# A change to a kernel

A Trainium2 kernel in Tile. Each change is traced through the code before it is run; then its result is given, and at the end why.

## The inputs

The reference program's inputs, by name, type and shape:

~~~text
x: float32 [4, 1024, 256]
ctx_1024: float32 [4, 77, 256]
_lenS2: int32 [4]
L0_attn_ln_w: float32 [256]
L0_attn_ln_b: float32 [256]
L0_attn_Wq: float32 [256, 256]
L0_attn_Wk: float32 [256, 256]
L0_attn_Wv: float32 [256, 512]
L0_attn_conv_q: float32 [256, 4]
L0_attn_conv_k: float32 [256, 4]
L0_attn_conv_v: float32 [512, 4]
L0_attn_Wb: float32 [256, 4]
L0_attn_Wa: float32 [256, 4]
L0_attn_A_log: float32 [4]
L0_attn_dt_bias: float32 [4]
L0_attn_Wg: float32 [256, 512]
L0_attn_norm_w: float32 [128]
L0_attn_Wo: float32 [512, 256]
L0_xattn_Wq: float32 [256, 1024]
L0_xattn_Wk: float32 [256, 1024]
L0_xattn_Wv: float32 [256, 1024]
L0_xattn_Wo: float32 [1024, 256]
L0_xattn_q_norm_w: float32 [64]
L0_xattn_k_norm_w: float32 [64]
L0_ffn_router_w: float32 [8, 256]
L0_ffn_gate_w: float32 [8, 256, 512]
L0_ffn_gate_b: float32 [8, 512]
L0_ffn_up_w: float32 [8, 256, 512]
L0_ffn_up_b: float32 [8, 512]
L0_ffn_down_w: float32 [8, 512, 256]
L0_ffn_down_b: float32 [8, 256]
~~~

## The kernel

This version passes the check below. Parts that the changes do not touch are left out, as marked.

~~~python
# ... lines 1 to 4 stand in the diff
from concourse import mybir
from concourse._compat import with_exitstack
F32 = mybir.dt.float32
I32 = mybir.dt.int32
AF = mybir.ActivationFunctionType
ALU = mybir.AluOpType
AX = mybir.AxisListType
PSUM = bass.MemoryType.PSUM
P = 128
B, T, D = 4, 1024, 256
NS = T // P
KC = D // P
H, HK, HV = 4, 64, 128
DV = H * HV
NCH = (2 * D + DV) // P
NQK = 2 * D // P
KCONV = 4
HALO = KCONV - 1
XH, XD, SC = 16, 64, 77
XC = XH * XD // P
# ... lines 25 to 31 stand in the diff
EW = 2 * KC * FF + FC * D
B_G, B_U, B_D = 0, NE * FF, 2 * NE * FF
C_LNW, C_LNB = 0, KC
C_CONV = 2 * KC
C_XQ = C_CONV + NCH * KCONV
C_XK = C_XQ + 1
C_GB = C_XK + 1
C_UB = C_GB + NE * FC
# ... lines 40 to 68 stand in the diff
    narrow[:, N_HEAD : N_HEAD + 2] = k // XD == np.arange(2)
# ... lines 70 to 76 stand in the diff
    nc = tc.nc
    mm = nc.tensor.matmul
    def bc(ap, shape):
        return ap.to_broadcast(shape)
    const = ctx.enter_context(tc.tile_pool(name="const", bufs=1))
    keep = ctx.enter_context(tc.tile_pool(name="keep", bufs=1))
    ps_pool = ctx.enter_context(tc.tile_pool(name="ps", bufs=8, space=PSUM))
    def bank(name):
        return ps_pool.tile([P, 512], F32, tag="bank", name=name)
    sq = const.tile([P, NSQ, P], F32, name="sq")
    nc.sync.dma_start(out=sq, in_=a["consts"])
    nw = const.tile([P, NNARROW], F32, name="nw")
    nc.sync.dma_start(out=nw, in_=a["narrow"])
    cols = const.tile([P, NCOLS], F32, name="cols")
    nc.sync.dma_start(out=cols, in_=a["cols"])
    rows = const.tile([P, NROWS], F32, name="rows")
    nc.sync.dma_start(out=rows, in_=a["rows"])
    ident, le, gt, nge, ones = (sq[:, n, :] for n in (K_ID, K_LE, K_GT, K_NGE, K_ONE))
    rw = const.tile([P, KC, NE], F32, name="rw")
# ... lines 96 to 101 stand in the diff
        nc.sync.dma_start(out=xt, in_=a["x"][:, i * P : (i + 1) * P, :].rearrange("b p d -> p b d"))
        xs.append(xt)
    xg = tc.dram_tile([NROW, D], F32, name="xg")
    yg = tc.dram_tile([NT * P, D], F32, name="yg")
    bd = tc.dram_tile([2 * NE * FC, P], F32, name="bd")
    pbr = bank("pbr")
    nc.tensor.transpose(pbr[0 : 2 * NE * FC, 0:P], cols[:, C_GB:NCOLS], ident)
    br = const.tile([2 * NE * FC, P], F32, name="br")
    nc.vector.tensor_copy(br, pbr[0 : 2 * NE * FC, 0:P])
# ... lines 111 to 119 stand in the diff
    def rsqrt(pool, src, n, eps, scale, name):
        r = pool.tile([P, n], F32, tag=name, name=name, bufs=4)
        nc.vector.tensor_scalar(r, src, scale, eps, ALU.mult, ALU.add)
        nc.gpsimd.tensor_tensor(r, r, nhalf[:, :n], ALU.pow)
        return r
    def layernorm(pool, dst, src, name):
        st = pool.tile([P, 6], F32, tag=f"st{name}", name=f"st{name}", bufs=4)
        mv = pool.tile([P, 2], F32, tag=f"mv{name}", name=f"mv{name}", bufs=4)
        nc.vector.bn_stats(st, src)
        nc.vector.bn_aggr(mv, st)
        r = rsqrt(pool, mv[:, 1:2], 1, EPS, 1.0, f"rs{name}")
        nc.vector.tensor_scalar(dst, src, mv[:, 0:1], r, ALU.subtract, ALU.mult)
    def interleave(*gens):
        gens = list(gens)
        while gens:
            for g in list(gens):
                if next(g, gens) is gens:
                    gens.remove(g)
# ... lines 138 to 144 stand in the diff
    off = 0
    for name, n in (("L0_attn_Wq", D), ("L0_attn_Wk", D), ("L0_attn_Wv", DV)):
        nc.scalar.dma_start(
            out=wqkv[:, :, off : off + n], in_=a[name].rearrange("(c p) n -> p c n", p=P)
        )
        off += n
    nc.scalar.dma_start(out=wba, in_=a["wba"].rearrange("(c p) n -> p c n", p=P))
    wg = wp.tile([P, KC, DV], F32, name="wg")
# ... lines 153 to 170 stand in the diff
            layernorm(slab, n, xs[i][:, b, :], "a")
            nrm.append(n)
        for c in range(KC):
            pt = bank("pt")
            for b in range(B):
                nc.tensor.transpose(
                    pt[:, b * P : (b + 1) * P], nrm[b][:, c * P : (c + 1) * P], ident
# ... lines 178 to 185 stand in the diff
                ALU.add,
            )
        pb = bank("pb")
        pba = pb[:, 0 : B * 2 * H].rearrange("p (b n) -> p b n", b=B)
        for b in range(B):
# ... lines 191 to 197 stand in the diff
                )
        yield
        def small(name):
            return slab.tile([P, B, H], F32, tag=name, name=name)
        beta, za, u, s, s2, p, g = (small(n) for n in ("beta", "za", "u", "s", "s2", "p", "g"))
        nc.scalar.activation(beta, pba[:, :, 0:H], AF.Exp, scale=-1.0)
        nc.vector.tensor_tensor(
            za,
            pba[:, :, H : 2 * H],
            bc(rows[:, R_DT : R_DT + H].unsqueeze(1), [P, B, H]),
            ALU.add,
        )
        nc.vector.tensor_scalar_add(beta, beta, 1.0)
        nc.vector.reciprocal(beta, beta)
        nc.vector.scalar_tensor_tensor(u, za, -1.0, za, ALU.mult, ALU.max)
        nc.scalar.activation(u, u, AF.Exp, scale=-1.0)
        nc.vector.tensor_scalar_add(s, u, 2.0)
        nc.vector.reciprocal(s, s)
# ... lines 216 to 223 left out
        nc.vector.tensor_tensor(g, g, bc(nega.unsqueeze(1), [P, B, H]), ALU.mult)
        nc.vector.tensor_scalar_max(g, g, -1e30)
        pd = bank("pd")
        for n, m in enumerate((le, gt, ones)):
            mm(
                pd[:, n * B * H : (n + 1) * B * H],
                lhsT=m,
                rhs=g.rearrange("p b h -> p (b h)"),
                start=True,
                stop=True,
            )
# ... lines 235 to 493 stand in the diff
        osq = work("sqr", [P, H, HV], bufs=3)
# ... lines 495 to 568 stand in the diff
    kbd = xk.tile([P, XC, B, 2 * SC], F32, name="kbd")
    nc.gpsimd.memset(kbd, 0.0)
    vs = xk.tile([SC, B, XH * XD], F32, name="vs")
    ctx_scope = ExitStack()
    cp = ctx_scope.enter_context(tc.tile_pool(name="cp", bufs=2))
    cx = cp.tile([SC, B, D], F32, name="cx", bufs=1)
    nc.sync.dma_start(out=cx, in_=a["ctx_1024"].rearrange("b s d -> s b d"))
    leni = cp.tile([P, B], I32, name="leni", bufs=1)
# ... lines 577 to 580 left out
    nc.vector.tensor_scalar(alive, lens[:SC], nw[:SC, N_PART : N_PART + 1], None, ALU.is_gt)
    bias = xk.tile([P, B, SC], F32, name="bias")
    for b in range(B):
        nc.vector.tensor_scalar(
            bias[:, b, :], nw[:, N_POS : N_POS + SC], lens[:, b : b + 1], -1e9, ALU.is_ge, ALU.mult
        )
    wqk = xk.tile([P, 1], F32, name="wqk")
    nc.vector.tensor_tensor(wqk, cols[:, C_XQ : C_XQ + 1], cols[:, C_XK : C_XK + 1], ALU.mult)
    cT = cp.tile([P, KC, B * SC], F32, name="cT", bufs=1)
    for c in range(KC):
        pt = bank("pc")
        for b in range(B):
            nc.tensor.transpose(
                pt[:, b * SC : (b + 1) * SC], cx[:, b, c * P : (c + 1) * P], ident[:SC, :SC]
            )
        nc.vector.tensor_copy(cT[:, c, :], pt[:, 0 : B * SC])
    def context(b):
        def projected(w, j):
            ps = bank("pkv")
            for kc in range(KC):
                mm(
                    ps[:SC, :],
                    lhsT=cT[:, kc, b * SC : (b + 1) * SC],
                    rhs=w[:, kc, j * 512 : (j + 1) * 512],
                    start=kc == 0,
                    stop=kc == KC - 1,
                )
            return ps[:SC, :]
        for j in range(2):
            pv = projected(xwv, j)
            yield
            nc.scalar.copy(vs[:, b, j * 512 : (j + 1) * 512], pv)
        for j in range(2):
            pk = projected(xwk, j)
            yield
            pk3 = pk.rearrange("p (h d) -> p h d", d=XD)
            ksq = cp.tile([SC, XH // 2, XD], F32, tag="ksq", name="ksq")
            nc.scalar.activation(ksq, pk3, AF.Square)
            ks = cp.tile([SC, XH // 2], F32, tag="ks", name="ks")
            nc.vector.tensor_reduce(ks, ksq, AX.X, ALU.add)
            kr = cp.tile([SC, XH // 2], F32, tag="kr", name="kr")
            nc.vector.tensor_scalar(kr, ks, 1.0 / XD, EPS, ALU.mult, ALU.add)
            nc.gpsimd.tensor_tensor(kr, kr, nhalf[:SC, : XH // 2], ALU.pow)
            nc.gpsimd.tensor_scalar_mul(kr, kr, alive[:, b : b + 1])
            kn = cp.tile([SC, XH // 2, XD], F32, tag="kn", name="kn", bufs=4)
            nc.vector.tensor_tensor(kn, pk3, bc(kr.unsqueeze(2), [SC, XH // 2, XD]), ALU.mult)
            yield
            pt = bank("pkt")
            for c in range(4):
                nc.tensor.transpose(
                    pt[:, c * SC : (c + 1) * SC],
                    kn[:, 2 * c : 2 * c + 2, :].rearrange("p h d -> p (h d)"),
                    ident[:SC, :SC],
                )
            yield
            for q in range(2):
                r = slice(q * XD, (q + 1) * XD)
                nc.vector.tensor_scalar_mul(
                    kbd[r, 4 * j : 4 * j + 4, b, q * SC : (q + 1) * SC],
                    pt[r, 0 : 4 * SC].rearrange("p (c s) -> p c s", s=SC),
                    wqk[r],
                )
    interleave(*(context(b) for b in range(B)))
    ctx_scope.close()
    xkv_scope.close()
    xq = x_scope.enter_context(tc.tile_pool(name="xq", bufs=2))
    def queries(i, t):
        xT = xp.tile([P, KC, B * P], F32, tag="xT", name="xT", bufs=1)
        for c in range(KC):
            pt = bank("pxt")
            for b in range(B):
                nc.tensor.transpose(
                    pt[:, b * P : (b + 1) * P], xs[i][:, b, c * P : (c + 1) * P], ident
                )
            yield
            nc.scalar.copy(xT[:, c, :], pt)
        t["qT"] = qT = xq.tile([P, XC, B * P], F32, tag="qT", name="qT")
        pss = bank("pss")
        for c in range(XC):
            pp = bank("pq")
            for kc in range(KC):
                mm(
                    pp,
                    lhsT=xwq[:, kc, c * P : (c + 1) * P],
                    rhs=xT[:, kc, :],
                    start=kc == 0,
                    stop=kc == KC - 1,
                )
            yield
            nc.scalar.copy(qT[:, c, :], pp)
            qsq = xp.tile([P, B * P], F32, tag="qsq", name="qsq")
            nc.scalar.activation(qsq, pp, AF.Square)
            yield
            for b in range(B):
                mm(
                    pss[:, b * XH + 2 * c : b * XH + 2 * c + 2],
                    lhsT=qsq[:, b * P : (b + 1) * P],
                    rhs=nw[:, N_HEAD : N_HEAD + 2],
# ... lines 679 to 681 left out
        ss = xp.tile([P, B, XH], F32, tag="qss", name="qss")
        nc.vector.tensor_copy(ss.rearrange("p b h -> p (b h)"), pss[:, 0 : B * XH])
        t["ss"] = ss
    def attend(i, b, t):
        rq = rsqrt(xp, t["ss"][:, b, :], XH, XD * EPS, 1.0, "rq")
        sc = xq.tile([P, XH, SC], F32, tag="sc", name="sc", bufs=4)
        for c0, n in ((0, 3), (3, 3), (6, 2)):
            ps = bank("psc")
            for c in range(c0, c0 + n):
                mm(
                    ps[:, (c - c0) * 2 * SC : (c - c0 + 1) * 2 * SC],
# ... lines 693 to 697 left out
            yield
            nc.vector.tensor_tensor(
                sc[:, 2 * c0 : 2 * (c0 + n), :],
                ps[:, 0 : n * 2 * SC].rearrange("p (h s) -> p h s", s=SC),
                bc(rq[:, 2 * c0 : 2 * (c0 + n)].unsqueeze(2), [P, 2 * n, SC]),
                ALU.mult,
            )
        nc.gpsimd.tensor_tensor(sc, sc, bc(bias[:, b : b + 1, :], [P, XH, SC]), ALU.add)
        yield
        top = xp.tile([P, XH], F32, tag="top", name="top", bufs=4)
        nc.vector.tensor_reduce(top, sc, AX.X, ALU.max)
        nc.vector.tensor_tensor(sc, sc, bc(top.unsqueeze(2), [P, XH, SC]), ALU.subtract)
        nc.scalar.activation(sc, sc, AF.Exp)
        yield
        den = xp.tile([P, XH], F32, tag="den", name="den", bufs=4)
        nc.vector.tensor_reduce(den, sc, AX.X, ALU.add)
        nc.vector.reciprocal(den, den)
        nc.gpsimd.tensor_tensor(sc, sc, bc(den.unsqueeze(2), [P, XH, SC]), ALU.mult)
        yield
        oT = xp.tile([P, XC, P], F32, tag="oT", name="oT", bufs=4)
        for g in range(4):
            pt = bank("pat")
            for h in range(4):
                nc.tensor.transpose(pt[:SC, h * P : (h + 1) * P], sc[:, 4 * g + h, :], ident)
            yield
            aT = xp.tile([SC, 4, P], F32, tag="aT", name="aT", bufs=3)
            if g % 2:
                nc.scalar.copy(aT.rearrange("p h t -> p (h t)"), pt[:SC, :])
            else:
                nc.vector.tensor_copy(aT.rearrange("p h t -> p (h t)"), pt[:SC, :])
            po = bank("pav")
            for h in range(4):
                r = slice((h % 2) * XD, (h % 2 + 1) * XD)
                mm(
                    po[r, (h // 2) * P : (h // 2 + 1) * P],
                    lhsT=vs[:, b, (4 * g + h) * XD : (4 * g + h + 1) * XD],
# ... lines 734 to 737 left out
            yield
            nc.scalar.copy(oT[:, 2 * g : 2 * g + 2, :].rearrange("p c t -> p (c t)"), po[:, 0 : 2 * P])
        px = bank("pxo")
        for c in range(XC):
            mm(px[:, 0:D], lhsT=oT[:, c, :], rhs=xwo[:, c, :], start=c == 0, stop=c == XC - 1)
        yield
        x2 = xp.tile([P, D], F32, tag="x2", name="x2")
        nc.vector.tensor_tensor(x2, xs[i][:, b, :], px[:, 0:D], ALU.add)
        layernorm(xp, xs[i][:, b, :], x2, "c")
    t = [{} for _ in range(NS)]
    interleave(queries(0, t[0]))
    for i in range(NS):
        ahead = [queries(i + 1, t[i + 1])] if i + 1 < NS else []
        interleave(*ahead, *(attend(i, b, t[i]) for b in range(B)))
    x_scope.close()
    xw_scope.close()
    ek = ctx.enter_context(tc.tile_pool(name="ek", bufs=1))
    r_scope = ExitStack()
    rp = r_scope.enter_context(tc.tile_pool(name="rp", bufs=1, side="right"))
    wall = ek.tile([P, NE * EW], F32, name="wall")
    for e in range(NE):
        for off, n, w in ((0, "gate_w", FF), (KC * FF, "up_w", FF), (2 * KC * FF, "down_w", D)):
# ... lines 760 to 764 left out
    ball = ek.tile([P, B_D + NE * D], F32, name="ball")
    nc.scalar.dma_start(out=ball[:, 0:B_D].rearrange("p (n c) -> p n c", c=P), in_=bc(bd.rearrange("(o n) c -> o n c", o=1), [P, 2 * NE * FC, P]))
    nc.scalar.dma_start(out=ball[:, B_D:], in_=bc(a["L0_ffn_down_b"].rearrange("(o e) d -> o (e d)", o=1), [P, NE * D]))
    def tiles():
        def t(name, shape, dt=F32):
            return rp.tile(shape, dt, name=name)
        full = t("full", [P, NE, T * B // P])
        nt, upto = t("nt", [P, NE]), t("upto", [P, NE])
        steps = nw[:, N_STEP : N_STEP + T * B // P].unsqueeze(1)
        count = t("count", [P, NE])
        nc.vector.tensor_tensor(count, free, nw[:, N_FREE : N_FREE + NE], ALU.subtract)
        nc.vector.tensor_tensor(
            full, bc(count.unsqueeze(2), [P, NE, T * B // P]), bc(steps, [P, NE, T * B // P]), ALU.is_gt
        )
        nc.vector.tensor_reduce(nt, full, AX.X, ALU.add)
        sq8 = t("sq8", [P, NE, NE])
        lt = nw[:, N_LT : N_LT + NE * NE].rearrange("p (e j) -> p e j", e=NE)
        nc.vector.tensor_tensor(sq8, bc(nt.unsqueeze(1), [P, NE, NE]), lt, ALU.mult)
        nc.vector.tensor_reduce(upto, sq8, AX.X, ALU.add)
        nc.vector.tensor_tensor(upto, upto, nt, ALU.add)
        past = t("past", [P, NT, NE])
        number = bc(nw[:, N_STEP : N_STEP + NT].unsqueeze(2), [P, NT, NE])
# ... lines 787 to 789 left out
        ex_, row = t("tex", [P, NT]), t("trow", [P, NT])
# ... lines 791 to 816 left out
    at = ek.tile([P, NS, B, 2], F32, name="at")
# ... lines 818 to 820 left out
    def route(i):
        xT = rp.tile([P, KC, B * P], F32, tag="xT", name="xT3")
        for c in range(KC):
            pt = bank("pet")
# ... lines 825 to 829 left out
        pr = bank("pr")
# ... lines 831 to 840 left out
        pw = rp.tile([P, B, NE], F32, tag="pw", name="pw")
# ... lines 842 to 850 left out
        big, same = (rp.tile([P, B, NE, NE], F32, tag=n, name=n) for n in ("big", "same"))
# ... lines 852 to 872 left out
        both = sel[:, 2].rearrange("p b e -> p (b e)")
# ... lines 874 to 915 left out
    ep = ctx.enter_context(tc.tile_pool(name="ep", bufs=2))
    SP, PE, DVE = (mybir.EngineType.SP, mybir.EngineType.PE, mybir.EngineType.DVE)
# ... lines 918 to 926 left out
    def turned(j):
        t = st[j]
        pt = bank("pmx")
# ... lines 930 to 933 left out
    def hidden(j):
# ... lines 935 to 939 left out
        pg, pu = bank("pgt"), bank("pup")
        for ps, off in ((pg, 0), (pu, KC * FF)):
# ... lines 942 to 949 left out
        sg = ep.tile([P, FF], F32, tag="sg", name="sge", bufs=2)
# ... lines 951 to 955 left out
    def turn_h(j):
        t = st[j]
        pt = bank("pmh")
# ... lines 959 to 978 left out
        for step, ahead in ((fetch, 3), (hidden, 0), (turn_h, -1), (turned, 1), (down, -1)):
# ... lines 980 to 1016 left out
def _laid_out(inputs):
# ... lines 1018 to 1021 left out
    cols = np.concatenate(
        [
# ... lines 1024 to 1026 left out
            np.tile(g["L0_xattn_q_norm_w"], P // XD).reshape(P, 1),
            np.tile(g["L0_xattn_k_norm_w"], P // XD).reshape(P, 1),
# ... lines 1029 to 1033 left out
    row = np.concatenate([g["L0_attn_A_log"], g["L0_attn_dt_bias"], g["L0_attn_norm_w"]])
    arrays = {k: g[k] for k in _WHOLE}
    arrays["cols"] = cols
    arrays["rows"] = np.tile(row[None, :], (P, 1))
# ... lines 1038 to 1056 left out
~~~

## The check

Each version is built for the chip and then run in the instruction-level simulator with its race detector on. The run must end, and the outputs must be finite and agree with the reference within bounds. A version can fail by a data race, a semaphore race, a deadlock, NaN or inf, wrong values, a read of memory that it has not written, or a refusal by the build. The simulator fills memory that was never written with NaN and refuses most reads of bytes that still belong to an earlier tile. Tile gives a tile its slot at its first write; tiles of one tag take their slots in the order in which the code first writes them, while other ready work may be reordered; a deadlock over slots is found when the kernel is built.

## Change 1, to the kernel above

~~~diff
--- before.py
+++ after.py
@@ -1,4 +1,5 @@
 from contextlib import ExitStack
+from itertools import chain
 import numpy as np
 import concourse.bass as bass
 import concourse.tile as tile
@@ -25,7 +26,8 @@
 NE, FF = 8, 512
 FC = FF // P
 EPS = 1e-5
-LEVELS = (2, 4, 8, 16, 32, 64)
+Q = 32
+NQ = P // Q
 NT = (2 * B * T + NE * (P - 1)) // P
 STRIDE = B * T
 NROW = NE * STRIDE + NE * P
@@ -40,29 +42,23 @@
 NCOLS = C_UB + NE * FC
 R_ALOG, R_DT, R_NW = 0, H, 2 * H
 NROWS = 2 * H + HV
-K_ID, K_LE, K_GT, K_NGE, K_ONE, K_M1, K_M1T = range(7)
-K_LEV = 7
-NSQ = K_LEV + len(LEVELS)
+K_ID, K_LE, K_GT, K_NGE, K_ONE = range(5)
+NSQ = 5
 N_POS, N_PART, N_HEAD = 0, SC, SC + 1
 N_LT = N_HEAD + 2
 N_FREE = N_LT + NE * NE
 N_STEP = N_FREE + NE
-NNARROW = N_STEP + max(NT, B * T // P)
+N_UNIT = N_STEP + max(NT, B * T // P)
+NNARROW = N_UNIT + Q * Q // 2
 def _consts():
     k = np.arange(P)[:, None]
     c = np.arange(P)[None, :]
-    def level(m):
-        return (k // m == c // m + 1) & ((c // m) % 2 == 0)
     sq = np.zeros((NSQ, P, P), np.float32)
     sq[K_ID] = k == c
     sq[K_LE] = k <= c
     sq[K_GT] = k > c
     sq[K_NGE] = -1.0 * (c >= k)
     sq[K_ONE] = 1.0
-    sq[K_M1] = level(1)
-    sq[K_M1T] = level(1).T
-    for n, m in enumerate(LEVELS):
-        sq[K_LEV + n] = level(m)
     narrow = np.zeros((P, NNARROW), np.float32)
     narrow[:, N_POS : N_POS + SC] = np.arange(SC)
     narrow[:, N_PART] = np.arange(P)
@@ -70,7 +66,10 @@
     e = np.arange(NE)
     narrow[:, N_LT : N_LT + NE * NE] = (e[None, :] < e[:, None]).reshape(-1)
     narrow[:, N_FREE : N_FREE + NE] = e * STRIDE - 1
-    narrow[:, N_STEP:] = np.arange(NNARROW - N_STEP) * P
+    narrow[:, N_STEP:N_UNIT] = np.arange(N_UNIT - N_STEP) * P
+    unit = np.eye(Q, dtype=np.float32).reshape(Q // 2, 2, Q)
+    narrow[: P // 2, N_UNIT:] = unit[:, 0].reshape(-1)
+    narrow[P // 2 :, N_UNIT:] = unit[:, 1].reshape(-1)
     return np.ascontiguousarray(sq.transpose(1, 0, 2)), narrow
 @with_exitstack
 def kernel_body(ctx: ExitStack, tc: tile.TileContext, a: dict, out: bass.AP):
@@ -96,6 +95,8 @@
     nc.scalar.dma_start(out=rw, in_=a["rwT"].rearrange("(c p) e -> p c e", p=P))
     nhalf = const.tile([P, XH], F32, name="nhalf")
     nc.gpsimd.memset(nhalf, -0.5)
+    phalf = const.tile([P, B], F32, name="phalf")
+    nc.gpsimd.memset(phalf, 0.5)
     xs = []
     for i in range(NS):
         xt = keep.tile([P, B, D], F32, tag=f"xs{i}", name=f"xs{i}")
@@ -111,9 +112,16 @@
     nc.sync.dma_start(out=bd, in_=br)
     zero = const.tile([P, 1, D], F32, name="zero")
     nc.gpsimd.memset(zero, 0.0)
+    ab = tc.dram_tile([2 * NQ * B * H, Q * Q], F32, name="ab")
+    ub = tc.dram_tile([2 * B * P, H * P], F32, name="ub")
+    for j in range(2):
+        nc.scalar.dma_start(
+            out=ub[j * B * P : (j + 1) * B * P, :].rearrange("(p r) (c d) -> p (r c) d", p=P, d=D),
+            in_=bc(zero, [P, B * H * P // D, D]),
+        )
     def clear(i):
         n = NROW // NS
-        nc.sync.dma_start(
+        nc.scalar.dma_start(
             out=xg[i * n : (i + 1) * n, :].rearrange("(p r) d -> p r d", p=P),
             in_=bc(zero, [P, n // P, D]),
         )
@@ -138,7 +146,7 @@
     scan_scope, proj_scope = ExitStack(), ExitStack()
     wp = scan_scope.enter_context(tc.tile_pool(name="dw", bufs=1))
     wk = scan_scope.enter_context(tc.tile_pool(name="dwk", bufs=2))
-    slab = scan_scope.enter_context(tc.tile_pool(name="dslab", bufs=3))
+    slab = scan_scope.enter_context(tc.tile_pool(name="dslab", bufs=2))
     pj = proj_scope.enter_context(tc.tile_pool(name="pj", bufs=1, side="right"))
     wqkv = pj.tile([P, KC, NCH * P], F32, name="wqkv")
     wba = pj.tile([P, KC, 2 * H], F32, name="wba")
@@ -153,18 +161,50 @@
     nc.scalar.dma_start(out=wg, in_=a["L0_attn_Wg"].rearrange("(c p) n -> p c n", p=P))
     wo = wp.tile([P, H, D], F32, name="wo")
     nc.scalar.dma_start(out=wo, in_=a["L0_attn_Wo"].rearrange("(h p) n -> p h n", p=P))
+    pnw = bank("pnw")
+    nc.tensor.transpose(pnw[:, 0:P], rows[:, R_NW : R_NW + HV], ident)
+    nwc = wp.tile([P, 1], F32, name="nwc")
+    nc.vector.tensor_scalar_mul(nwc, pnw[:, 0:1], HV**0.5)
+    nc.vector.tensor_scalar_mul(
+        wo.rearrange("p h n -> p (h n)"), wo.rearrange("p h n -> p (h n)"), nwc
+    )
     nega = pj.tile([P, H], F32, name="nega")
     nc.scalar.activation(nega, rows[:, R_ALOG : R_ALOG + H], AF.Exp)
     nc.vector.tensor_scalar(nega, nega, 1e30, -1.0, ALU.min, ALU.mult)
     state = []
     for b in range(B):
-        s = wp.tile([P, 2, 2 * HV], F32, tag=f"state{b}", name=f"state{b}")
+        s = wp.tile([P, 2, HV], F32, tag=f"state{b}", name=f"state{b}")
         nc.gpsimd.memset(s, 0.0)
         state.append(s)
-    halo = pj.tile([P, NCH, B, HALO], F32, name="halo")
-    nc.gpsimd.memset(halo, 0.0)
+    before = []
+    def convolve(dst, c, nT):
+        w0 = C_CONV + c * KCONV
+        for j in range(2):
+            pp = bank("pp")
+            for kc in range(KC):
+                mm(
+                    pp[:, 0 : 2 * (HALO + P)],
+                    lhsT=wqkv[:, kc, c * P : (c + 1) * P],
+                    rhs=nT[:, kc, 2 * j : 2 * j + 2, :].rearrange("p b t -> p (b t)"),
+                    start=kc == 0,
+                    stop=kc == KC - 1,
+                )
+            yield
+            pre = pp[:, 0 : 2 * (HALO + P)].rearrange("p (b t) -> p b t", b=2)
+            ch = dst[:, 2 * j : 2 * j + 2, :]
+            nc.scalar.activation(ch, pre[:, :, 0:P], AF.Identity, scale=cols[:, w0 : w0 + 1])
+            for n in range(1, KCONV):
+                nc.vector.scalar_tensor_tensor(
+                    ch, pre[:, :, n : n + P], cols[:, w0 + n : w0 + n + 1], ch, ALU.mult, ALU.add
+                )
+        nc.scalar.activation(dst, dst, AF.Silu)
     def project(i, made):
-        nT = slab.tile([P, KC, B * P], F32, tag="nT", name="nT")
+        nT = slab.tile([P, KC, B, HALO + P], F32, tag="nT", name="nT")
+        if i:
+            nc.gpsimd.tensor_copy(nT[:, :, :, 0:HALO], before[-1][:, :, :, P:])
+        else:
+            nc.gpsimd.memset(nT[:, :, :, 0:HALO], 0.0)
+        before.append(nT)
         nrm = []
         for b in range(B):
             n = pj.tile([P, D], F32, tag="nrm", name="nrm", bufs=4)
@@ -178,8 +218,8 @@
                 )
             yield
             nc.vector.tensor_scalar(
-                nT[:, c, :],
-                pt,
+                nT[:, c, :, HALO:],
+                pt.rearrange("p (b t) -> p b t", b=B),
                 cols[:, C_LNW + c : C_LNW + c + 1],
                 cols[:, C_LNB + c : C_LNB + c + 1],
                 ALU.mult,
@@ -191,7 +231,7 @@
             for kc in range(KC):
                 mm(
                     pba[:, b, :],
-                    lhsT=nT[:, kc, b * P : (b + 1) * P],
+                    lhsT=nT[:, kc, b, HALO:],
                     rhs=wba[:, kc, :],
                     start=kc == 0,
                     stop=kc == KC - 1,
@@ -235,259 +275,275 @@
         yield
         ex = slab.tile([P, 3, B, H], F32, tag="ex", name="ex")
         nc.scalar.activation(ex.rearrange("p n b h -> p (n b h)"), pd[:, 0 : 3 * B * H], AF.Exp)
-        nb, cw, cd = (small(n) for n in ("nb", "cw", "cd"))
-        nc.vector.tensor_scalar_mul(nb, beta, -1.0)
-        nc.vector.tensor_scalar_mul(cw, ex[:, 0], -1.0)
-        nc.vector.tensor_tensor(cd, ex[:, 1], beta, ALU.mult)
         el = slab.tile([P, B, 2], F32, tag="el", name="el")
         whole = ex[:, 2].rearrange("p b (r q) -> p b r q", q=2)
         for par in range(2):
             h0 = par * HK
             nc.vector.tensor_copy(el[h0 : h0 + HK], whole[h0 : h0 + HK, :, :, par])
-        chans = []
-        for c in range(NCH):
-            pp = bank("pp")
-            for kc in range(KC):
-                mm(
-                    pp,
-                    lhsT=wqkv[:, kc, c * P : (c + 1) * P],
-                    rhs=nT[:, kc, :],
-                    start=kc == 0,
-                    stop=kc == KC - 1,
-                )
-            yield
-            pre = pj.tile([P, B, HALO + P], F32, tag="pre", name="pre", bufs=2)
-            nc.gpsimd.tensor_copy(pre[:, :, 0:HALO], halo[:, c])
-            nc.scalar.copy(pre[:, :, HALO:], pp.rearrange("p (b t) -> p b t", b=B))
-            nc.gpsimd.tensor_copy(halo[:, c], pre[:, :, P : P + HALO])
-            ch = pj.tile([P, B, P], F32, tag=f"ch{c}", name="ch", bufs=2)
-            w0 = C_CONV + c * KCONV
-            nc.vector.tensor_scalar_mul(ch, pre[:, :, 0:P], cols[:, w0 : w0 + 1])
-            for j in range(1, KCONV):
-                nc.vector.scalar_tensor_tensor(
-                    ch, pre[:, :, j : j + P], cols[:, w0 + j : w0 + j + 1], ch, ALU.mult, ALU.add
-                )
-            nc.scalar.activation(ch, ch, AF.Silu)
-            chans.append(ch)
-        made.update(nT=nT, chans=chans, g=g, ex=ex, nb=nb, cw=cw, cd=cd, el=el)
+        qw = slab.tile([P, B, 2, H], F32, tag="qw", name="qw")
+        nc.vector.tensor_copy(qw[:, :, 0, :], ex[:, 0])
+        nc.vector.tensor_scalar_mul(qw[:, :, 1, :], ex[:, 0], -1.0)
+        kq = [slab.tile([P, 2, B, P], F32, tag=f"kq{r}", name="kq") for r in range(2)]
+        pss = bank("pss")
+        for r in range(2):
+            for n in range(2):
+                yield from convolve(kq[r][:, n], (1 - n) * 2 + r, nT)
+                sqr = wk.tile([P, B, P], F32, tag="sqr", name="sqr", bufs=3)
+                nc.scalar.activation(sqr, kq[r][:, n], AF.Square)
+                yield
+                for b in range(B):
+                    o = (n * B + b) * H + 2 * r
+                    mm(
+                        pss[:, o : o + 2],
+                        lhsT=sqr[:, b, :],
+                        rhs=nw[:, N_HEAD : N_HEAD + 2],
+                        start=True,
+                        stop=True,
+                    )
+        yield
+        eq, rk, ik, nb, cd = (small(n) for n in ("eq", "rk", "ik", "nb", "cd"))
+        both = pss[:, 0 : 2 * B * H].rearrange("p (n b h) -> p n b h", n=2, b=B)
+        nc.vector.tensor_scalar(eq, both[:, 1], 1e-6, EPS * HV * HK, ALU.add, ALU.mult)
+        nc.vector.tensor_scalar_add(ik, both[:, 0], 1e-6)
+        nc.vector.reciprocal(rk, ik)
+        nc.gpsimd.tensor_tensor(ik, ik, bc(phalf.unsqueeze(2), [P, B, H]), ALU.pow)
+        nc.vector.scalar_tensor_tensor(nb, beta, -1.0, rk, ALU.mult, ALU.mult)
+        nc.vector.scalar_tensor_tensor(cd, ex[:, 1], -1.0, nb, ALU.mult, ALU.mult)
+        made.update(nT=nT, kq=kq, g=g, nb=nb, cd=cd, ik=ik, eq=eq, el=el, qw=qw)
+    def values(made):
+        made["v"] = v = [slab.tile([P, B, P], F32, tag=f"v{c}", name="v") for c in range(H)]
+        for c in range(H):
+            yield from convolve(v[c], NQK + c, made["nT"])
     def work(name, shape, **kw):
         return wk.tile(shape, F32, tag=name, name=name, **kw)
-    def scale(dst, src, by, n):
-        nc.gpsimd.tensor_tensor(dst, src, bc(by.unsqueeze(2), [P, H, n]), ALU.mult)
-    def prepare(b, made, t):
-        g, ex, chans = made["g"], made["ex"], made["chans"]
-        pt = bank("ptok")
-        for c in range(NQK):
-            nc.tensor.transpose(pt[:, c * P : (c + 1) * P], chans[c][:, b, :], ident)
+    def prepare(i, b, made, t):
+        g, kq = made["g"], made["kq"]
         ee = work("ee", [P, H, 2, P])
         nc.gpsimd.tensor_tensor(
             ee[:, :, 1, :], bc(le.unsqueeze(1), [P, H, P]), bc(g[:, b, :].unsqueeze(2), [P, H, P]), ALU.mult
         )
         yield
-        pt3 = pt.rearrange("p (h d) -> p h d", d=HK)
-        sqr = work("sqr", [P, 2 * H, HK], bufs=3)
-        nc.scalar.activation(sqr, pt3, AF.Square)
-        ss = slab.tile([P, 2 * H], F32, tag="ss", name="ss", bufs=4)
-        nc.vector.tensor_reduce(ss, sqr, AX.X, ALU.add)
-        rr = rsqrt(slab, ss, 2 * H, 1e-6, 1.0, "rr")
-        nc.gpsimd.tensor_scalar_mul(rr[:, 0:H], rr[:, 0:H], HK**-0.5)
         pe = bank("pe")
         mm(pe, lhsT=gt, rhs=ee[:, :, 1, :], start=True, stop=True)
         nc.scalar.activation(ee[:, :, 0, :], pe.rearrange("p (h t) -> p h t", h=H), AF.Exp)
-        scale(ee[:, :, 0, :], ee[:, :, 0, :], made["nb"][:, b, :], P)
         nc.gpsimd.tensor_tensor(
             ee[:, :, 1, :], ee[:, :, 0, :], bc(nge.unsqueeze(1), [P, H, P]), ALU.mult
         )
         yield
-        qk = work("qk", [P, 2 * H, HK])
-        nc.vector.tensor_tensor(qk, pt3, bc(rr.unsqueeze(2), [P, 2 * H, HK]), ALU.mult)
-        t["kw"], t["kd"] = work("kw", [P, H, HK], bufs=4), work("kd", [P, H, HK], bufs=4)
-        qd = work("qd", [P, H, HK], bufs=3)
-        scale(qd, qk[:, :H], ex[:, 0, b, :], HK)
-        scale(t["kw"], qk[:, H:], made["cw"][:, b, :], HK)
-        scale(t["kd"], qk[:, H:], made["cd"][:, b, :], HK)
+        t["bp"] = bp = work("bp", [P, H, 2, P], bufs=6)
+        for par in range(2):
+            h0 = slice(par * HK, (par + 1) * HK)
+            pk = bank("pk")
+            for r in range(2):
+                mm(
+                    pk[:, r * 2 * P : (r + 1) * 2 * P],
+                    lhsT=kq[r][h0, 0, b, :],
+                    rhs=kq[r][h0, :, b, :],
+                    start=True,
+                    stop=True,
+                )
+            yield
+            for r in range(2):
+                h = 2 * r + par
+                nc.vector.scalar_tensor_tensor(
+                    bp[:, h],
+                    pk[:, r * 2 * P : (r + 1) * 2 * P].rearrange("p (n t) -> p n t", n=2),
+                    made["nb"][:, b, h : h + 1],
+                    ee[:, h],
+                    ALU.mult,
+                    ALU.mult,
+                )
+        for j in range(NQ):
+            r0 = ((i % 2) * NQ + j) * B * H + b * H
+            nc.sync.dma_start(
+                out=ab[r0 : r0 + H, :].rearrange("h (s t) -> s h t", s=Q),
+                in_=bp[j * Q : (j + 1) * Q, :, 0, j * Q : (j + 1) * Q],
+            )
+    def blocks(i, parts):
+        n = NQ * B * H
+        am = slab.tile([P, Q, Q], F32, tag="am", name="am", bufs=1)
+        for half in range(2):
+            nc.sync.dma_start(
+                out=am[half * n : (half + 1) * n].rearrange("p s t -> p (s t)"),
+                in_=ab[(i % 2) * n : (i % 2 + 1) * n, :],
+            )
+        ut = slab.tile([P, Q // 2, Q], F32, tag="ut", name="ut", bufs=1)
+        pr = slab.tile([P, Q // 2, Q], F32, tag="pr", name="pr", bufs=1)
+        nc.gpsimd.tensor_copy(ut.rearrange("p r t -> p (r t)"), nw[:, N_UNIT:])
+        yield
+        for k in range(Q - 1):
+            r, w = k // 2 + 1, Q - 1 - k
+            nc.vector.tensor_tensor(
+                pr[:, :r, :w],
+                bc(ut[:, :r, k : k + 1], [P, r, w]),
+                bc(am[:, k : k + 1, k + 1 :], [P, r, w]),
+                ALU.mult,
+            )
+            nc.vector.tensor_tensor(
+                ut[:, :r, k + 1 :], ut[:, :r, k + 1 :], pr[:, :r, :w], ALU.add
+            )
+            if k % 4 == 3:
+                yield
+        base = (i % 2) * B * P
+        whole = ub[base : base + B * P, :].rearrange(
+            "(b j r q) (h c) -> q j b h r c", b=B, j=NQ, q=2, h=H
+        )
+        for j in range(NQ):
+            for half in range(2):
+                p0 = half * n + j * B * H
+                for b in range(B):
+                    nc.sync.dma_start(
+                        out=whole[half, j, b, :, :, j * Q : (j + 1) * Q],
+                        in_=ut[p0 + b * H : p0 + (b + 1) * H],
+                    )
+        for b in range(B):
+            parts[b]["tt"] = tt = work("tt", [P, H, P], bufs=5)
+            nc.sync.dma_start(
+                out=tt.rearrange("p h t -> p (h t)"), in_=ub[base + b * P : base + (b + 1) * P, :]
+            )
+    def invert(t):
+        bp, tt = t["bp"], t["tt"]
+        pw = bank("pw")
+        for h in range(H):
+            nc.tensor.transpose(pw[:, h * P : (h + 1) * P], tt[:, h, :], ident)
+        yield
+        tr = work("tr", [P, H, P])
+        nc.scalar.copy(tr.rearrange("p h t -> p (h t)"), pw)
+        lo, hi = slice(0, Q), slice(Q, 2 * Q)
+        early, late = (slice(0, Q), slice(2 * Q, 3 * Q)), (slice(Q, 2 * Q), slice(3 * Q, P))
+        pl = bank("pl")
+        for h in range(H):
+            for e, l in zip(early, late):
+                mm(
+                    pl[l, h * Q : (h + 1) * Q],
+                    lhsT=bp[e, h, 0, l],
+                    rhs=tr[e, h, e],
+                    start=True,
+                    stop=True,
+                )
+        yield
+        p1 = work("p1", [P, H, P], bufs=3)
+        for n, l in enumerate(late):
+            (nc.scalar.copy if n else nc.vector.tensor_copy)(
+                p1[l, :, 0:Q], pl[l, 0 : H * Q].rearrange("p (h t) -> p h t", h=H)
+            )
+        pu = bank("pu")
+        for h in range(H):
+            for e, l in zip(early, late):
+                mm(
+                    pu[e, h * Q : (h + 1) * Q],
+                    lhsT=p1[l, h, 0:Q],
+                    rhs=tt[l, h, l],
+                    start=True,
+                    stop=True,
+                )
+            mm(pu[hi, h * Q : (h + 1) * Q], lhsT=tt[hi, h, hi], rhs=p1[hi, h, 0:Q], start=True, stop=True)
+        yield
+        pu3 = pu[:, 0 : H * Q].rearrange("p (h t) -> p h t", h=H)
+        nc.vector.tensor_copy(tr[hi, :, lo], pu3[hi])
+        for n, (e, l) in enumerate(zip(early, late)):
+            (nc.vector.tensor_copy if n else nc.scalar.copy)(tt[e, :, l], pu3[e])
+        e, l = slice(0, P // 2), slice(P // 2, P)
+        pl = bank("pl")
+        for h in range(H):
+            mm(pl[l, h * HK : (h + 1) * HK], lhsT=bp[e, h, 0, l], rhs=tr[e, h, e], start=True, stop=True)
+        yield
+        nc.vector.tensor_copy(p1[l, :, 0:HK], pl[l, 0 : H * HK].rearrange("p (h t) -> p h t", h=H))
+        pu = bank("pu")
+        for h in range(H):
+            mm(pu[e, h * HK : (h + 1) * HK], lhsT=p1[l, h, 0:HK], rhs=tt[l, h, l], start=True, stop=True)
+        yield
+        nc.vector.tensor_copy(tt[e, :, l], pu[e, 0 : H * HK].rearrange("p (h t) -> p h t", h=H))
+    def with_state(ps, w, h, b, start, stop):
+        h0 = slice((h % 2) * HK, (h % 2 + 1) * HK)
+        mm(
+            ps[:, h * HV : (h + 1) * HV],
+            lhsT=w[h0, h // 2, :],
+            rhs=state[b][h0, h // 2, :],
+            start=start,
+            stop=stop,
+        )
+    def scan(i, b, made, t):
+        tt, bp, nT, kq = t["tt"], t["bp"], made["nT"], made["kq"]
+        pt = bank("ptok")
+        for n in range(2):
+            for r in range(2):
+                c = 2 * n + r
+                nc.tensor.transpose(pt[:, c * P : (c + 1) * P], kq[r][:, 1 - n, b, :], ident)
         pv = bank("pv")
         for c in range(H):
-            nc.tensor.transpose(pv[:, c * P : (c + 1) * P], chans[NQK + c][:, b, :], ident)
-        yield
-        t["vt"] = work("vt", [P, H, HV], bufs=4)
-        nc.scalar.copy(t["vt"].rearrange("p h v -> p (h v)"), pv)
-        pq = bank("pq")
-        for r in range(2):
-            for n, h0 in enumerate((H, 0)):
-                nc.tensor.transpose(
-                    pq[:, (2 * r + n) * P : (2 * r + n + 1) * P],
-                    qk[:, h0 + 2 * r : h0 + 2 * r + 2, :].rearrange("p h d -> p (h d)"),
-                    ident,
-                )
-        yield
-        kqT = work("kqT", [P, 2, 2, P])
-        nc.scalar.copy(kqT.rearrange("p r n t -> p (r n t)"), pq)
+            nc.tensor.transpose(pv[:, c * P : (c + 1) * P], made["v"][c][:, b, :], ident)
+        yield
+        qk = work("qk", [P, 2 * H, HK])
+        nc.vector.tensor_tensor(
+            qk,
+            pt.rearrange("p (h d) -> p h d", d=HK),
+            bc(made["qw"][:, b].rearrange("p n h -> p (n h)").unsqueeze(2), [P, 2 * H, HK]),
+            ALU.mult,
+        )
+        kd, vt = work("kd", [P, H, HK]), work("vt", [P, H, HV])
+        for h in range(H):
+            nc.scalar.activation(
+                kd[:, h], pt[:, (H + h) * HK : (H + h + 1) * HK], AF.Identity,
+                scale=made["cd"][:, b, h : h + 1],
+            )
+            nc.scalar.activation(
+                vt[:, h], pv[:, h * HV : (h + 1) * HV], AF.Identity,
+                scale=made["ik"][:, b, h : h + 1],
+            )
         pqd = bank("pqd")
         for r in range(2):
             nc.tensor.transpose(
                 pqd[:, r * P : (r + 1) * P],
-                qd[:, 2 * r : 2 * r + 2, :].rearrange("p h d -> p (h d)"),
+                qk[:, 2 * r : 2 * r + 2, :].rearrange("p h d -> p (h d)"),
                 ident,
             )
-        yield
-        t["qdT"] = work("qdT", [P, 2, P], bufs=4)
-        nc.scalar.copy(t["qdT"].rearrange("p r t -> p (r t)"), pqd[:, 0 : 2 * P])
-        t["bp"] = bp = work("bp", [P, H, 2, P], bufs=4)
-        for par in range(2):
-            h0 = par * HK
-            pk = bank("pk")
-            for r in range(2):
-                mm(
-                    pk[:, r * 2 * P : (r + 1) * 2 * P],
-                    lhsT=kqT[h0 : h0 + HK, r, 0, :],
-                    rhs=kqT[h0 : h0 + HK, r, :, :].rearrange("p n t -> p (n t)"),
-                    start=True,
-                    stop=True,
-                )
-            yield
-            nc.vector.tensor_tensor(
-                bp.rearrange("p (r q) n t -> p r q (n t)", q=2)[:, :, par, :],
-                pk.rearrange("p (r x) -> p r x", r=2),
-                ee.rearrange("p (r q) n t -> p r q (n t)", q=2)[:, :, par, :],
-                ALU.mult,
-            )
-    def invert(t):
-        bp = t["bp"]
-        pw = bank("pw")
-        for h in range(H):
-            nc.tensor.transpose(pw[:, h * P : (h + 1) * P], bp[:, h, 0, :], ident)
-        tr = work("tr", [P, H, P], bufs=4)
-        t["tt"] = tt = work("tt", [P, H, P], bufs=4)
-        ib = bc(ident.unsqueeze(1), [P, H, P])
-        m1, m1t = (bc(sq[:, n, :].unsqueeze(1), [P, H, P]) for n in (K_M1, K_M1T))
-        nc.gpsimd.tensor_tensor(tt, bp[:, :, 0, :], m1t, ALU.mult)
-        nc.gpsimd.tensor_tensor(tt, tt, ib, ALU.add)
-        yield
-        nc.vector.tensor_tensor(tr, pw.rearrange("p (h t) -> p h t", h=H), m1, ALU.mult)
-        nc.vector.tensor_tensor(tr, tr, ib, ALU.add)
-        for n, m in enumerate(LEVELS):
-            def half(x, k, m=m):
-                return x.rearrange("p h (j k m) -> p h j k m", k=2, m=m)[:, :, :, k, :]
-            pl = bank("pl")
-            for h in range(H):
-                mm(
-                    pl[:, h * HK : (h + 1) * HK],
-                    lhsT=bp[:, h, 0, :],
-                    rhs=half(tr, 0)[:, h],
-                    start=True,
-                    stop=True,
-                )
-            p1 = work("p1", [P, H, P], bufs=4)
-            nc.gpsimd.memset(half(p1, 1), 0.0)
-            yield
-            mask = half(sq[:, K_LEV + n : K_LEV + n + 1, :], 0)
-            nc.vector.tensor_tensor(
-                half(p1, 0),
-                pl[:, 0 : H * HK].rearrange("p (h j m) -> p h j m", h=H, m=m),
-                bc(mask, [P, H, HK // m, m]),
-                ALU.mult,
-            )
-            pu = bank("pu")
-            for h in range(H):
-                if m < P // 2:
-                    mm(
-                        pu[:, h * HK : (h + 1) * HK],
-                        lhsT=tt[:, h, :],
-                        rhs=half(p1, 0)[:, h],
-                        start=True,
-                        stop=True,
-                    )
-                mm(
-                    pu[:, (H + h) * HK : (H + h + 1) * HK],
-                    lhsT=p1[:, h, :],
-                    rhs=half(tt, 1)[:, h],
-                    start=True,
-                    stop=True,
-                )
-            yield
-            for k, x in ((0, tr), (1, tt)):
-                if k == 1 or m < P // 2:
-                    nc.vector.tensor_tensor(
-                        half(x, k),
-                        half(x, k),
-                        pu[:, k * H * HK : (k + 1) * H * HK].rearrange(
-                            "p (h j m) -> p h j m", h=H, m=m
-                        ),
-                        ALU.add,
-                    )
-    def scan(i, b, made, t):
-        tt, bp, nT = t["tt"], t["bp"], made["nT"]
         pwt = bank("pwt")
         for h in range(H):
             h0 = (h % 2) * HK
             mm(
                 pwt[h0 : h0 + HK, (h // 2) * P : (h // 2 + 1) * P],
-                lhsT=t["kw"][:, h, :],
+                lhsT=qk[:, H + h, :],
                 rhs=tt[:, h, :],
                 start=True,
                 stop=True,
             )
         yield
-        wt = work("qd", [P, 2, P], bufs=3)
+        qdT = work("qdT", [P, 2, P])
+        nc.scalar.copy(qdT.rearrange("p r t -> p (r t)"), pqd[:, 0 : 2 * P])
+        wt = work("wt", [P, 2, P])
         nc.scalar.copy(wt.rearrange("p r t -> p (r t)"), pwt[:, 0 : 2 * P])
         py = bank("py")
+        for h in (0, 2):
+            with_state(py, wt, h, b, h == 0, False)
         for h in range(H):
-            mm(
-                py[:, h * HV : (h + 1) * HV],
-                lhsT=tt[:, h, :],
-                rhs=t["vt"][:, h, :],
-                start=h == 0,
-                stop=False,
-            )
-        for r in range(2):
-            mm(
-                py[:, r * 2 * HV : (r + 1) * 2 * HV],
-                lhsT=wt[:, r, :],
-                rhs=state[b][:, r, :],
-                start=False,
-                stop=r == 1,
-            )
-        yield
-        y = work("p1", [P, H, HV], bufs=4)
+            mm(py[:, h * HV : (h + 1) * HV], lhsT=tt[:, h, :], rhs=vt[:, h, :], start=False, stop=False)
+        for h in (1, 3):
+            with_state(py, wt, h, b, False, h == 3)
+        yield
+        y = work("y", [P, H, HV])
         nc.vector.tensor_copy(y.rearrange("p h v -> p (h v)"), py)
         po = bank("po")
-        for r in range(2):
-            mm(
-                po[:, r * 2 * HV : (r + 1) * 2 * HV],
-                lhsT=t["qdT"][:, r, :],
-                rhs=state[b][:, r, :],
-                start=r == 0,
-                stop=False,
-            )
+        for h in (0, 2):
+            with_state(po, qdT, h, b, h == 0, False)
         for h in range(H):
-            mm(
-                po[:, h * HV : (h + 1) * HV],
-                lhsT=bp[:, h, 1, :],
-                rhs=y[:, h, :],
-                start=False,
-                stop=h == H - 1,
-            )
+            mm(po[:, h * HV : (h + 1) * HV], lhsT=bp[:, h, 1, :], rhs=y[:, h, :], start=False, stop=False)
+        for h in (1, 3):
+            with_state(po, qdT, h, b, False, h == 3)
         pst = bank("pst")
         for h in range(H):
             h0 = (h % 2) * HK
             mm(
                 pst[h0 : h0 + HK, (h // 2) * HV : (h // 2 + 1) * HV],
-                lhsT=t["kd"][:, h, :],
+                lhsT=kd[:, h, :],
                 rhs=y[:, h, :],
                 start=True,
                 stop=True,
             )
-        for h in range(H):
-            r, q = h // 2, h % 2
-            s = state[b][q * HK : (q + 1) * HK, r, q * HV : (q + 1) * HV]
+        for r in range(2):
+            s = state[b][:, r, :]
             nc.vector.scalar_tensor_tensor(
-                s,
-                s,
-                made["el"][q * HK : (q + 1) * HK, b, r : r + 1],
-                pst[q * HK : (q + 1) * HK, r * HV : (r + 1) * HV],
-                ALU.mult,
-                ALU.add,
+                s, s, made["el"][:, b, r : r + 1], pst[:, r * HV : (r + 1) * HV], ALU.mult, ALU.add
             )
         yield
         po3 = po.rearrange("p (h v) -> p h v", h=H)
@@ -495,74 +551,76 @@
         nc.scalar.activation(osq, po3, AF.Square)
         so = slab.tile([P, H], F32, tag="so", name="so", bufs=4)
         nc.vector.tensor_reduce(so, osq, AX.X, ALU.add)
-        ro = rsqrt(slab, so, H, EPS, 1.0 / HV, "ro")
+        nc.vector.tensor_tensor(so, so, made["eq"][:, b, :], ALU.add)
+        nc.gpsimd.tensor_tensor(so, so, nhalf[:, :H], ALU.pow)
         yield
         pg = bank("pg")
         for kc in range(KC):
             mm(
                 pg,
-                lhsT=nT[:, kc, b * P : (b + 1) * P],
+                lhsT=nT[:, kc, b, HALO:],
                 rhs=wg[:, kc, :],
                 start=kc == 0,
                 stop=kc == KC - 1,
             )
         sg = work("sqr", [P, H, HV], bufs=3)
         nc.scalar.activation(sg, pg.rearrange("p (h v) -> p h v", h=H), AF.Silu)
-        nc.gpsimd.tensor_tensor(
-            sg, sg, bc(rows[:, R_NW : R_NW + HV].unsqueeze(1), [P, H, HV]), ALU.mult
-        )
-        og = work("tr", [P, H, HV], bufs=4)
-        nc.vector.tensor_tensor(og, po3, bc(ro.unsqueeze(2), [P, H, HV]), ALU.mult)
+        og = work("og", [P, H, HV])
+        nc.vector.tensor_tensor(og, po3, bc(so.unsqueeze(2), [P, H, HV]), ALU.mult)
         nc.gpsimd.tensor_tensor(og, og, sg, ALU.mult)
         yield
         pot = bank("pot")
         for h in range(H):
             nc.tensor.transpose(pot[:, h * P : (h + 1) * P], og[:, h, :], ident)
         yield
-        ot = work("tt", [P, H, P], bufs=4)
+        ot = work("ot", [P, H, P])
         nc.scalar.copy(ot.rearrange("p h t -> p (h t)"), pot)
         px = bank("px")
         for h in range(H):
             mm(px[:, 0:D], lhsT=ot[:, h, :], rhs=wo[:, h, :], start=h == 0, stop=h == H - 1)
         yield
-        x1 = work("qd", [P, D], bufs=3)
+        x1 = work("x1", [P, D], bufs=1)
         nc.vector.scalar_tensor_tensor(x1, xs[i][:, b, :], 2.0, px[:, 0:D], ALU.mult, ALU.add)
         layernorm(slab, xs[i][:, b, :], x1, "b")
     made = [{} for _ in range(NS)]
     parts = [[{} for _ in range(B)] for _ in range(NS)]
-    def ready(i, b):
-        while "chans" not in made[i]:
-            yield
-        yield from prepare(b, made[i], parts[i][b])
-    def turn(i, b):
-        if i >= 0:
-            yield from scan(i, b, made[i], parts[i][b])
-        if i + 1 < NS:
-            yield from ready(i + 1, b)
+    def scans(i, *batches):
+        return [scan(i, b, made[i], parts[i][b]) for b in batches]
+    def prepared(i):
+        gens = [prepare(i, b, made[i], parts[i][b]) for b in range(B)]
+        return [chain(*gens[n::2]) for n in range(2)]
+    def inverted(i):
+        gens = [invert(parts[i][b]) for b in range(B)]
+        return [chain(*gens[n::2]) for n in range(2)]
     interleave(project(0, made[0]))
-    interleave(*(ready(0, b) for b in (0, 1)))
+    interleave(*prepared(0))
+    interleave(blocks(0, parts[0]), values(made[0]))
     for i in range(NS):
         clear(i)
-        ahead = [project(i + 1, made[i + 1])] if i + 1 < NS else []
-        interleave(*(invert(parts[i][b]) for b in (0, 1)), *(turn(i - 1, b) for b in (2, 3)), *ahead)
         if i + 1 == NS:
             break
-        interleave(*(invert(parts[i][b]) for b in (2, 3)), *(turn(i, b) for b in (0, 1)))
+        n = i + 1
+        interleave(*inverted(i), project(n, made[n]))
+        interleave(*prepared(n), *scans(i, 0, 1))
+        interleave(blocks(n, parts[n]), *scans(i, 2, 3), values(made[n]))
     proj_scope.close()
     xw_scope, xkv_scope = ExitStack(), ExitStack()
-    xw = xw_scope.enter_context(tc.tile_pool(name="xw", bufs=1, side="right"))
     xkv = xkv_scope.enter_context(tc.tile_pool(name="xkv", bufs=1, side="right"))
+    xwk = xkv.tile([P, KC, XH * XD], F32, name="xwk")
+    xwv = xkv.tile([P, KC, XH * XD], F32, name="xwv")
+    def xload(w, n):
+        nc.sync.dma_start(out=w, in_=a[f"L0_xattn_{n}"].rearrange("(c p) n -> p c n", p=P))
+    xload(xwk, "Wk")
+    xload(xwv, "Wv")
+    interleave(*inverted(i))
+    interleave(*scans(i, 0, 1))
+    interleave(*scans(i, 2, 3))
+    scan_scope.close()
+    xw = xw_scope.enter_context(tc.tile_pool(name="xw", bufs=1))
     xwq = xw.tile([P, KC, XH * XD], F32, name="xwq")
     xwo = xw.tile([P, XC, D], F32, name="xwo")
-    xwk = xkv.tile([P, KC, XH * XD], F32, name="xwk")
-    xwv = xkv.tile([P, KC, XH * XD], F32, name="xwv")
-    for w, n in ((xwk, "Wk"), (xwv, "Wv"), (xwq, "Wq"), (xwo, "Wo")):
-        nc.sync.dma_start(
-            out=w, in_=a[f"L0_xattn_{n}"].rearrange("(c p) n -> p c n", p=P)
-        )
-    interleave(*(invert(parts[i][b]) for b in (2, 3)), *(turn(i, b) for b in (0, 1)))
-    interleave(*(turn(i, b) for b in (2, 3)))
-    scan_scope.close()
+    xload(xwq, "Wq")
+    xload(xwo, "Wo")
     x_scope = ExitStack()
     xk = x_scope.enter_context(tc.tile_pool(name="xk", bufs=1))
     xp = x_scope.enter_context(tc.tile_pool(name="xp", bufs=2))
~~~

### Trace

1. Hunks in order.
 - `chain` import.
 - `Q=32`, `NQ=4`; the level masks go, `NSQ` becomes 5.
 - `nw` gains 512 columns from `N_UNIT`.
 - `phalf`; DRAM tiles `ab` [128,1024] and `ub` [1024,512], with `ub` zeroed; `clear` moves to the scalar queue.
 - `slab` bufs 3 to 2; `wo` scaled by `nwc`; `state` halves; `halo` goes.
 - `convolve`; `nT` gets halo columns; q/k stay unnormalised in `kq`.
 - New `prepare`, `blocks`, `invert`, `with_state`, `scan`; new schedule; `xw` moves left after `scan_scope.close()`.

2. Constants. `unit[:, 0]` is rows 0,2,..,30 of the identity, on partitions 0-63; `unit[:, 1]` the odd rows on 64-127. `N_STEP:N_UNIT` keeps its old width. `ut` receives 16*32 = 512 columns from `nw[:, N_UNIT:]`. Widths agree.

3. Does `nwc` hold the norm weight per partition? `rows` is one row tiled over 128 partitions, so its transpose has weight v on partition v in each column. `wo` is "(h p) n -> p h n", p = v. The factor `HV**0.5` must be matched later (step 6).

4. Convolution. `pp` width is 2*(3+128) = 262 fp32, inside one bank. Tap n reads `pre[:, :, n:n+P]`, tap 3 reaching column 130. For i=0 the halo is memset; for i>0 it copies `before[-1][:, :, :, P:]`, columns 128-130, written by the previous project. The projection has no bias, so zero input gives the old zero halo. The Vector ops take one PSUM input (`pre`) and one SBUF input (`ch`).

5. `pss`: columns (n*4+b)*4+2r, 32 in all, each matmul start and stop, so a cleared bit loses no partial sum. n=0 convolves channel 2+r (k), n=1 channel r (q); `both[:, 1]` is q, as `eq` needs. GpSimd touches only `ik`, `phalf` and other SBUF tiles.

6. Does the algebra survive without normalisation? Let N be the k norm. `bp[s,t]` = -beta k_s.k_t e/N_s² is the old matrix times N_t/N_s, so its inverse scales likewise. `vt` is scaled by `ik`=N, giving y' = N y. The `wt` term uses -ex0 k, unnormalised, matching. `cd` = ex1*beta/N² with y' restores k̂ beta y; `bp[:, h, 1]` does the same for q. The output is then too large by |q|*sqrt(64); `eq` = (|q|²+1e-6)*EPS*HV*HK added to `so` and the sqrt(HV) in `wo` make the RMS norm exact. It closes.

7. DRAM indices. `r0` = ((i%2)*4+j)*16+4b; the last trip, i odd, j=3, b=3, gives 124, rows 124-127 of 128. `am` loads the 64 rows twice. `ut` partition half*64+j*16+4b+h matches `p0 + b*H`. `whole[half, j, b, :, :, j * Q : (j + 1) * Q]` has shape [4,16,32], as the `ut` slice has. Row b*128+32j+2r+half is right.

8. Substitution. k=0: r=1, w=31; k=15: r=8, w=16; k=30: r=16, w=1. `am[:, k, k+1:]` has 31-k columns = w. Rows with 2r+half <= k are the only nonzero ones and are covered. The unmasked lower part of `bp` is never used: only columns beyond k, and in `invert` blocks with e before l. `pr` is read only where just written. `tt` is read whole in `invert`; off-diagonal zeros come from the two `ub` fills on rows 0-511 and 512-1023, and later trips overwrite only diagonal blocks.

9. `invert`. `pl[l]` = (U11 A12)ᵀ; `pu[e]` = U11 A12 U22; `pu[hi]` is its transpose, placed in `tr[hi, :, lo]`. At 64, `tr[0:64, h, 0:64]` is then complete and `tt[64:, h, 64:]` holds its U12. `p1` is read on 32-63 and 96-127, then 64-127, all written. Starts 0/32/64/96 are legal tile positions under the Trainium skill's tensor engine page.

10. Do row tiles collide in one bank? In `pl`, row tile 0 writes partitions 32-63 while row tile 64 writes 96-127 of the same bank. The Trainium skill's PSUM page quotes a vendor rule that different row tiles may not access one bank at once, yet its measured collision is per bank and 32-partition quadrant, and different quadrants may be accessed at once. In `pu`, quadrant 0 gets only row tile 32, quadrant 2 only 96, quadrant 1 only 32. No quadrant sees two row tiles. By the measured rule it is clean; a stricter bank-only check would object, so some risk stays.

11. `with_state` reads rows 0-63 for h=0,2 and 64-127 for h=1,3 into all quadrants of `py`. Between the two pairs stand four full-K matmuls on the same bank, which occupy all row groups, and matmuls complete in order per the Trainium skill. `start` is on h=0 only, clearing the whole bank's bits; h=2 overwrites, then later ones add or overwrite as needed. `po` is the same. In `prepare` each `par` has its own bank.

12. Slots of `bp`, 6 for up to 8 tiles. At `interleave(*prepared(n), *scans(i, 0, 1))` four old are live; b=0,1 of n take slots 5 and 6 in round 4. Each chain first writes its second `bp` in round 8; `scan` reads old `bp` last in round 4 (the `po` group). Freed in time. Afterwards 2 old + 4 new = 6.

13. Slots of `tt`, 5. `blocks` yields 8 times and first writes the new tiles in round 9; scans 2,3 read theirs last in round 3, and those of 0,1 are done. Four fit. `ee`, 2: a chain's second `ee` is written after its first is last read. `nT`, `kq`, `v`, small tiles at 2 hold trips i and i+1; trip i+2 starts after all scans of i. `am`, `ut`, `pr` at 1 are used by one `blocks` at a time.

14. Banks, 8: two scans hold at most two each across a yield, two prepares one each, project two beside two inverts of one each. No trip needs a ninth.

15. Space: `wk` stays near 85 KiB; `slab` gains about 40 KiB for `kq`, `v`, `am`, `ut`, `pr` and loses 4; `pj` loses about 37, `state` 4, `sq` less `nw` 2. Growth is negative. `xw` opens before and closes after `x_scope`, so the left stack stays nested.

16. Names: `made["v"]` is set before the scans of its trip; `t["tt"]` is fetched when the generator first runs, after `blocks`. After `break`, i = 7 and the remaining calls use it. Ordering through `ab` and `ub` rests on tracked DRAM tiles.

17. Weighing: no certain fault. The riskiest new access is the pair of row tiles writing one `pl` bank in `invert`; `for e, l in zip(early, late)` gives each its own quadrant and closes it. The DRAM round trip through `ub` comes next. The forecast is a pass, with a bank conflict the likeliest alternative.

Verdict before the run: it passes the check (chance of passing: 75 in 100).

### Result

The version failed with a data race.

~~~text
PsumBankConflict: PSUM bank conflict (core 0): PE WRITE(py_1075) and the earlier PE WRITE(py_1075) both use PSUM bank 3, partitions 0-31, and nothing orders them: the earlier instruction is PE instruction #304 and engine PE is only synchronized with PE instructions through #298. PSUM collision: two Tensor Engine matmuls from different row tiles (stationary operands at SBUF partitions 0 and 64, tiling mode 64x128) write the same PSUM bank quadrant (partitions 0-127 and 0-127) without ordering. The PE array runs different row tiles of one tiling mode concurrently; on trn2 this is NRT error 1004 (PSUM_COLLISION) at 4 or more fp32 columns per matmul and silently wrong sums at 1-2 columns.
Prior Instruction I-1077 :  PE Matmult out=[dt.float32@py_1075_set+256:[[512, 128], [1, 128]]] in=[dt.float32@state0_140_set+128:[[256, 64], [1, 128]], dt.float32@wt_1073_set+128:[[256, 64], [1, 128]]] start_tensor_calc=False stop_tensor_calc=False tile_size=(64, 128) tile_position=(0, 0) 
Current Instruction I-1082 :  PE Matmult out=[dt.float32@py_1075_set+128:[[512, 128], [1, 128]]] in=[dt.float32@state0_140_set+16384:[[256, 64], [1, 128]], dt.float32@wt_1073_set+16384:[[256, 64], [1, 128]]] start_tensor_calc=False stop_tensor_calc=False tile_size=(64, 128) tile_position=(64, 0) 
~~~

## Trying a fix

Step 11 saw these accesses but wrongly cleared them. The message sets I-1077 against I-1082, both writing py_1075 in bank 3, partitions 0-127. Column 256 and tile position (0, 0) mark I-1077 as head 2; column 128 and (64, 0) mark I-1082 as head 1. `with_state` takes K rows from `h0`, so even heads use row tile 0 and odd heads row tile 64, and both fill every quadrant of one bank. The four full-K matmuls between them leave PE synchronized only through #298, before #304, so nothing orders the pair. The half-height operands in `with_state` set it off; `po` has the same slip. A repair can keep the row tiles out of each other's bank. One bank per head parity does so while keeping the halved `state`; restoring block-diagonal state would undo that.

~~~diff
--- before.py
+++ after.py
@@ -458,5 +458,5 @@
         h0 = slice((h % 2) * HK, (h % 2 + 1) * HK)
         mm(
-            ps[:, h * HV : (h + 1) * HV],
+            ps[h % 2][:, (h // 2) * HV : (h // 2 + 1) * HV],
             lhsT=w[h0, h // 2, :],
             rhs=state[b][h0, h // 2, :],
@@ -464,4 +464,6 @@
             stop=stop,
         )
+    def parity(x, q):
+        return x.rearrange("p (r q) v -> p r q v", q=2)[:, :, q, :]
     def scan(i, b, made, t):
         tt, bp, nT, kq = t["tt"], t["bp"], made["nT"], made["kq"]
@@ -514,21 +516,32 @@
         wt = work("wt", [P, 2, P])
         nc.scalar.copy(wt.rearrange("p r t -> p (r t)"), pwt[:, 0 : 2 * P])
-        py = bank("py")
-        for h in (0, 2):
-            with_state(py, wt, h, b, h == 0, False)
-        for h in range(H):
-            mm(py[:, h * HV : (h + 1) * HV], lhsT=tt[:, h, :], rhs=vt[:, h, :], start=False, stop=False)
-        for h in (1, 3):
-            with_state(py, wt, h, b, False, h == 3)
+        py = [bank("py") for _ in range(2)]
+        for h in range(H):
+            with_state(py, wt, h, b, h < 2, False)
+        for h in range(H):
+            mm(
+                py[h % 2][:, (h // 2) * HV : (h // 2 + 1) * HV],
+                lhsT=tt[:, h, :],
+                rhs=vt[:, h, :],
+                start=False,
+                stop=h >= 2,
+            )
         yield
         y = work("y", [P, H, HV])
-        nc.vector.tensor_copy(y.rearrange("p h v -> p (h v)"), py)
-        po = bank("po")
-        for h in (0, 2):
-            with_state(po, qdT, h, b, h == 0, False)
-        for h in range(H):
-            mm(po[:, h * HV : (h + 1) * HV], lhsT=bp[:, h, 1, :], rhs=y[:, h, :], start=False, stop=False)
-        for h in (1, 3):
-            with_state(po, qdT, h, b, False, h == 3)
+        for q in range(2):
+            nc.vector.tensor_copy(
+                parity(y, q), py[q][:, 0 : 2 * HV].rearrange("p (r v) -> p r v", r=2)
+            )
+        po = [bank("po") for _ in range(2)]
+        for h in range(H):
+            with_state(po, qdT, h, b, h < 2, False)
+        for h in range(H):
+            mm(
+                po[h % 2][:, (h // 2) * HV : (h // 2 + 1) * HV],
+                lhsT=bp[:, h, 1, :],
+                rhs=y[:, h, :],
+                start=False,
+                stop=h >= 2,
+            )
         pst = bank("pst")
         for h in range(H):
@@ -547,7 +560,8 @@
             )
         yield
-        po3 = po.rearrange("p (h v) -> p h v", h=H)
+        po3 = [x[:, 0 : 2 * HV].rearrange("p (r v) -> p r v", r=2) for x in po]
         osq = work("sqr", [P, H, HV], bufs=3)
-        nc.scalar.activation(osq, po3, AF.Square)
+        for q in range(2):
+            nc.scalar.activation(parity(osq, q), po3[q], AF.Square)
         so = slab.tile([P, H], F32, tag="so", name="so", bufs=4)
         nc.vector.tensor_reduce(so, osq, AX.X, ALU.add)
@@ -567,5 +581,8 @@
         nc.scalar.activation(sg, pg.rearrange("p (h v) -> p h v", h=H), AF.Silu)
         og = work("og", [P, H, HV])
-        nc.vector.tensor_tensor(og, po3, bc(so.unsqueeze(2), [P, H, HV]), ALU.mult)
+        for q in range(2):
+            nc.vector.tensor_tensor(
+                parity(og, q), po3[q], bc(parity(so.unsqueeze(2), q), [P, 2, HV]), ALU.mult
+            )
         nc.gpsimd.tensor_tensor(og, og, sg, ALU.mult)
         yield
~~~

Each `py` or `po` bank now sees only one row tile besides full-K matmuls, and its own first matmul clears its bits. Two scans can hold four `po` banks; two `pk` and a transient `pst` or `pg` make seven. In round 4 two `py` and two `po` of one scan, two `py` of the other and two `pk` reach eight only until the `y` copies release theirs. SBUF does not grow. The main doubt is a later fault so far hidden. Chance of passing: 72 in 100.

The patched version passed the check.

The pass confirms the cure: each `py` and `po` bank now receives one row tile besides full-K matmuls. The halved `state` stays. Given up are one more bank for each `py` and each `po` of a scan, and single Vector and Scalar instructions, now split by head parity. The `po` half, which no run tested alone, is not proven to have failed, and the patched version was not run on a chip.

## Why change 1 failed

The deciding rule is on the Trainium skill's PSUM page: row tiles of one tiling mode that write one bank and quadrant collide, and keeping them apart is left to software. Tile adds nothing beyond queue order between two TensorE writes to a bank of one tile, as here in `py`. Before the change, `state` was block-diagonal and these matmuls contracted all 128 rows, so no second row tile existed.

Whether a chip is harmed is unclear: the message gives an error for such pairs, but whether four intervening full-height matmuls keep them apart was not tested.

The trace in hindsight. Step 11 went wrong. It found the exact accesses, then closed the case because four full-K matmuls "occupy all row groups, and matmuls complete in order".

Completion in order is not absence of overlap. The Trainium skill's tensor engine page shows row tiles about 4 ns apart in start while starts and ends stay in program order. That the full-height matmuls separate the two tiles was assumed. `for h in (0, 2)` and `for h in (1, 3)` with one `py` showed the case before the run.

Step 17 then ranked `pl` as the riskiest place and omitted `py`. Step 10's quadrant count for `pl` and `pu` holds: the patch leaves those lines alone, and the patched version passed the check.

To carry over. When matmuls use different row tiles of one tiling mode, as after a split of all 128 rows into 64-row halves, check that no two of those tiles write the same PSUM bank and quadrant without a synchronization that orders them; different columns, queue order or full-height matmuls between them do not count as order for this checker.
